# A change to a kernel

A Trainium2 kernel in raw Bass. Each change is traced through the code before it is run; then its result is given, and at the end why.

## The inputs

From the reference program:

~~~python
kernel_name = 'mk_dlrm_tower_d1_rec_r8_82cdd1'
~~~

The reference program's inputs, by name, type and shape:

~~~text
r_dense_x: float32 [2048, 128]
ids: int32 [2048, 26]
tbl_0: float32 [1250, 128]
tbl_1: float32 [1250, 128]
tbl_2: float32 [1250, 128]
tbl_3: float32 [12500, 128]
tbl_4: float32 [1250, 128]
tbl_5: float32 [12500, 128]
tbl_6: float32 [1000, 128]
tbl_7: float32 [125000, 128]
tbl_8: float32 [12500, 128]
tbl_9: float32 [12500, 128]
tbl_10: float32 [12500, 128]
tbl_11: float32 [1000, 128]
tbl_12: float32 [1000, 128]
tbl_13: float32 [1250, 128]
tbl_14: float32 [1000, 128]
tbl_15: float32 [1000, 128]
tbl_16: float32 [12500, 128]
tbl_17: float32 [1000, 128]
tbl_18: float32 [12500, 128]
tbl_19: float32 [12500, 128]
tbl_20: float32 [1250, 128]
tbl_21: float32 [1000, 128]
tbl_22: float32 [1250, 128]
tbl_23: float32 [1250, 128]
tbl_24: float32 [1000, 128]
tbl_25: float32 [1000, 128]
W_top1: float32 [479, 512]
b_top1: float32 [512]
W_top2: float32 [512, 256]
b_top2: float32 [256]
W_top3: float32 [256, 1]
~~~

## The kernel

This version passes the check below. Lines that stand in the diff are not repeated here, as marked.

~~~python
from contextlib import ExitStack
import concourse.bass as bass
import numpy as np
from concourse import mybir
B, D, F = 2048, 128, 27
SIZES = [1250, 1250, 1250, 12500, 1250, 12500, 1000, 125000, 12500, 12500, 12500, 1000, 1000,
         1250, 1000, 1000, 12500, 1000, 12500, 12500, 1250, 1000, 1250, 1250, 1000, 1000]
P = 128
NB, TL, Q, G = 8, 2, 4, 32
C = B // NB
ROWS = 125
NT = 10
RESIDENT = sorted(range(26), key=lambda f: SIZES[f])[:NT]
# ... lines 14 to 20 stand in the diff
STAGES, UNIT = 5, 8 * D
TABLE_UNITS = [(j, c, min(8, CHUNKS[j] - c)) for j in range(NT) for c in range(0, CHUNKS[j], 8)]
UNITS_UPTO = [sum(1 for u in TABLE_UNITS if u[0] <= j) for j in range(NT)]
NU = len(TABLE_UNITS)
W_UNITS = 3
IDB = 5
H1, H2 = 512, 256
PAIRS = F * (F - 1) // 2
# ... lines 29 to 34 stand in the diff
    return flat
def w1_order():
    def row(a, b):
# ... lines 38 to 45 stand in the diff
    with ExitStack() as ctx:
        def sb(name, shape, dt=fp32):
            return ctx.enter_context(nc.sbuf_tensor(name, shape, dt))
        def ps(name, shape, dt=fp32):
            return ctx.enter_context(nc.psum_tensor(name, shape, dt))
        def sem(name):
            return ctx.enter_context(nc.semaphore(name))
        ident = sb("ident", [P, P])
        ones = sb("ones", [P, 1])
        rowid = {n: sb(f"rowid{n}", [P, n]) for n in sorted(set(CHUNKS))}
        ids_all = sb("ids_all", [P, NB, TL, NG], i32)
# ... lines 57 to 63 stand in the diff
        zc = sb("zc", [P, F, TL * G])
# ... lines 65 to 71 stand in the diff
        dense_hi, dense_lo = (sb(n, [P, C], f32r) for n in ("dense_hi", "dense_lo"))
# ... lines 73 to 111 stand in the diff
        unit_loaded = [sem(f"unit_loaded{i}") for i in range(STAGES)]
        weights_loaded = sem("weights_loaded")
        hi_ready = sem("hi_ready")
        lo_ready = sem("lo_ready")
        onehot_ready = sem("onehot_ready")
        onehot_used = sem("onehot_used")
        picked_copied = sem("picked_copied")
        rows_transposed, transposed_copied = sem("rows_transposed"), sem("transposed_copied")
        products_ready, products_copied = sem("products_ready"), sem("products_copied")
        dense_hi_ready, dense_lo_ready = sem("dense_hi_ready"), sem("dense_lo_ready")
        z_hi_ready, z_lo_ready = ([sem(f"{n}{k}") for k in range(ZC)] for n in ("z_hi_ready", "z_lo_ready"))
# ... lines 123 to 129 stand in the diff
        l3_full, y_ready = sem("l3_full"), sem("y_ready")
        y_stored = sem("y_stored")
        PAIR = NT // 2
        TU = (NG + 3) // 4
        TSIZE = [min(4, NG - 4 * u) for u in range(TU)]
        GS = 16
# ... lines 136 to 163 stand in the diff
        @block.sync
        def _(sp):
            def load_dense(b):
                sp.dma_start(dense_x[:, :], dense_t[:, bass.ds(b * C, C)]).then_inc(dense_loaded, 16)
            def load_idb(b, j):
                sp.dma_start(idb[:, j % IDB, :], col_ids[j, bass.ds(b * C, C)].partition_broadcast(P)).then_inc(idb_loaded[j % IDB], 16)
            def stage_free(i):
                if i >= STAGES:
                    sp.wait_ge(hi_ready, i - STAGES + 1)
                    sp.wait_ge(lo_ready, i - STAGES + 1)
            def load_unit(i):
                j, c, n = TABLE_UNITS[i]
                stage_free(i)
                src = tables[RESIDENT[j]].rearrange("(p c) d -> p (c d)", c=CHUNKS[j])
                for rows_ in (slice(0, 112), slice(112, ROWS)):
                    sp.dma_start(stage[rows_, i % STAGES, 0:n * D],
                                 src[rows_, c * D:(c + n) * D]).then_inc(unit_loaded[i % STAGES], 16)
            sp.dma_start(ids_all[:, 0, :, :], row_ids[:, 0]).then_inc(ids0_loaded, 16)
            load_idb(0, 0)
            load_unit(0)
            for j in range(1, IDB):
                load_idb(0, j)
                load_unit(j)
            load_dense(0)
            sp.dma_start(ids_all[:, 1:NB, :, :], row_ids[:, 1:NB]).then_inc(ids_loaded, 16)
# ... lines 189 to 209 stand in the diff
                sp.dma_start(y[bass.ds(b * C, C), :].rearrange("s o -> o s"), ys[:, :]).then_inc(y_stored, 16)
            def exchange(b):
# ... lines 212 to 217 stand in the diff
                    sp.wait_ge(products_copied, g_use(b, t, GU - 1) + 1)
                    first, n = (t * G, G) if last_block(b) else (0, TL * G)
                    for q in range(Q):
                        c = q * TL * G + first
                        sp.dma_start(scratch.rearrange("(i j) c -> i j c", j=F)[:, :, c:c + n],
                                     zc[32 * q:32 * q + F, :, first:first + n]).then_inc(scratch_written, 16)
                sp.wait_ge(scratch_written, (b + (TL if last_block(b) else 1)) * Q * 16)
                base = scratch[0:1, :].offset
                for k in range(ZC):
                    n = min(ZI, F - 1 - ZI * k)
                    src = bass.AP(scratch.tensor, base + (28 * ZI * k + 1) * C, [[28 * C, n], [C, ZD], [1, C]])
                    sp.dma_start(z[0:n * ZD, k, :], src).then_inc(z_loaded[k], 16)
                src = bass.AP(scratch.tensor, base + 14 * C, [[28 * C, ZD], [1, C]])
# ... lines 231 to 241 stand in the diff
                sp.wait_ge(dense_hi_ready, b)
                sp.wait_ge(dense_lo_ready, b)
                load_dense(b)
            early_idb(1)
            next_dense(1)
            exchange(0)
            with sp.Fori(1, NB - 1) as b:
                late_idb(b)
                early_idb(b + 1)
                next_dense(b + 1)
                exchange(b)
                store_y(b - 1)
            late_idb(NB - 1)
            exchange(NB - 1)
            store_y(NB - 2)
            store_y(NB - 1)
            sp.wait_ge(y_stored, NB * 16)
        @block.gpsimd
        def _(pool):
            def gather(b, t):
                for k, f in enumerate(GATHERED):
                    if k % 4 == 0 and b > 0:
                        pool.wait_ge(rows_transposed, (b - 1) * TL * TU + t * TU + k // 4 + 1)
                    pool.indirect_dma_start(
                        out=rows[:, t, k, :], out_offset=None, in_=tables[f],
                        in_offset=bass.IndirectOffsetOnAxis(ap=ids_all[:, b, t, k:k + 1], axis=0),
                    ).then_inc(gathered[t][k // 4], 16)
            pool.memset(ident[:, :], 0.0).then_inc(memset_done, 1)
            for n in rowid:
                pool.iota(rowid[n][:, :], pattern=[[1, n]], base=0, channel_multiplier=n,
                          allow_small_or_imprecise_dtypes=True).then_inc(consts_ready, 1)
            pool.wait_ge(memset_done, 1)
            pool.affine_select(out=ident[:, :], in_=ident[:, :], compare_op=ALU.not_equal, fill=1.0,
                               base=0, pattern=[[-1, P]], channel_multiplier=1).then_inc(consts_ready, 1)
            pool.wait_ge(ids0_loaded, 16)
            for t in range(TL):
                gather(0, t)
            pool.wait_ge(ids_loaded, 16)
            for b in range(1, NB):
                for t in range(TL):
                    gather(b, t)
        @block.tensor
        def _(pe):
            def pick_rows(b, j):
                if j == 0 and not early(b, 1):
                    pe.wait_ge(picked_copied, b * PAIR)
                if j == 0 and not early(b, 2):
                    pe.wait_ge(y_ready, b - 1)
                if j % 2 == 0 and j >= 4:
                    pe.wait_ge(picked_copied, b * PAIR + j // 2 - 1)
                if early(b, 1):
# ... lines 293 to 304 stand in the diff
                if not early(n, 2):
                    pe.wait_ge(transposed_copied, n - 1)
                for f in range(4 * u, 4 * u + TSIZE[u]):
# ... lines 308 to 376 stand in the diff
                                                start=(i == 0), stop=(i == H2 // P - 1))
                else:
                    pe.wait_ge(terms_ready, b + 1)
                    nc.tensor.matmul(l3_bank[:, 0:C], ones_r[:, :], terms_lo[:, :], start=True, stop=False)
                    last = nc.tensor.matmul(l3_bank[:, 0:C], ones_r[:, :], terms_hi[:, :], start=False, stop=True)
                last.then_inc(l3_full, 1)
            pe.wait_ge(banks_cleared, len(gram))
# ... lines 384 to 422 stand in the diff
                    last = nc.scalar.copy(out, src[:, :, :, t, :, :])
                last.then_inc(picked_copied, 1)
            def copy_transposed(b, t, u):
                act.wait_ge(rows_transposed, (b * TL + t) * TU + u + 1)
                nf = TSIZE[u]
                nc.scalar.copy(feature(t, NT + 4 * u, nf),
                               ring_t[(t * TU + u) % 2][:, 0:nf * P].rearrange("d (f s e) -> d f s e", f=nf, e=2)).then_inc(transposed_copied, 1)
            def table_hi(i):
                j, c, n = TABLE_UNITS[i]
                act.wait_ge(unit_loaded[i % STAGES], 32 * (i // STAGES + 1))
                nc.scalar.copy(tab_hi[0:ROWS, FIRST[j] + c:FIRST[j] + c + n, :].rearrange("p c d -> p (c d)"),
                               stage[0:ROWS, i % STAGES, 0:n * D]).then_inc(hi_ready, 1)
            def weight_hi(part):
                i = NU + part
# ... lines 437 to 459 stand in the diff
                for k in range(ZC):
                    act.wait_ge(z_loaded[k], (b + 1) * ZDMAS[k] * 16)
                    nc.scalar.copy(z_hi[0:ZROWS, k, :], z[0:ZROWS, k, :]).then_inc(z_hi_ready[k], 1)
            def round_dense(b):
                act.wait_ge(dense_loaded, (b + 1) * 16)
# ... lines 465 to 479 stand in the diff
                if not early(b, 1):
                    act.wait_ge(y_stored, b * 16)
                nc.scalar.copy(ys[0:1, :], l3_bank[:, 0:C]).then_inc(y_ready, 1)
            def copy_dense(b):
                act.wait_ge(dense_loaded, (b + 1) * 16)
                if not early(b, 1):
                    act.wait_ge(products_ready, b * TL * GU)
# ... lines 487 to 505 stand in the diff
                    step(0, i - 1)
            round_dense(0)
# ... lines 508 to 549 stand in the diff
                                        ALU.subtract).then_inc(dense_lo_ready, 1)
            def round_z(b, k):
                dve.wait_ge(z_loaded[k], (b + 1) * ZDMAS[k] * 16)
                nc.vector.tensor_copy(z_hi[0:ZROWS, k, :], z[0:ZROWS, k, :]).then_inc(z_hi_ready[k], 1)
            def z_rest(b, k):
# ... lines 555 to 570 stand in the diff
                dve.wait_ge(h2_scaled, b + 1)
                nc.vector.scalar_tensor_tensor(h2[:, 0, :], h2[:, 1, :], w3s[:, 1:2], h2[:, 0, :],
                                               ALU.mult, ALU.add).then_inc(h2_summed, 1)
                dve.wait_ge(h2_summed, b + 1)
                nc.vector.tensor_copy(terms_hi[:, :], h2[:, 0, :]).then_inc(terms_hi_ready, 1)
                dve.wait_ge(terms_hi_ready, b + 1)
                nc.vector.tensor_tensor(terms_lo[:, :], h2[:, 0, :], terms_hi[:, :].bitcast(fp32),
                                        ALU.subtract).then_inc(terms_ready, 1)
            def table_lo(i):
                j, c, n = TABLE_UNITS[i]
                dve.wait_ge(hi_ready, i + 1)
                hi, lo = (x[0:ROWS, FIRST[j] + c:FIRST[j] + c + n, :].rearrange("p c d -> p (c d)") for x in (tab_hi, tab_lo))
                nc.vector.tensor_tensor(lo, stage[0:ROWS, i % STAGES, 0:n * D], hi.bitcast(fp32), ALU.subtract).then_inc(lo_ready, 1)
            def weight_lo(part):
                i = NU + part
# ... lines 586 to 592 stand in the diff
                    w2_parts = (x[:, :, :].rearrange("p k n -> p (k n)") for x in (w2_lo, w2_hi))
                    last = nc.vector.tensor_tensor(next(w2_parts), stage[:, i % STAGES, :], next(w2_parts).bitcast(fp32), ALU.subtract)
                last.then_inc(lo_ready, 1)
            for bank in gram:
                nc.vector.memset(bank[:, :], 0.0).then_inc(banks_cleared, 1)
            nc.vector.memset(ones[:, :], 1.0).then_inc(ones_set, 1)
# ... lines 599 to 604 stand in the diff
                table_lo(i)
                if 1 <= i < NT:
                    compare_table(0, i)
# ... lines 608 to 642 stand in the diff
    nc = _bacc.Bacc("TRN2", target_bir_lowering=False, num_devices=1)
    arrays, args = {}, {}
    def give(name, a):
        a = np.ascontiguousarray(a)
        arrays[f"in_{name}"] = a
        args[name] = nc.dram_tensor(f"in_{name}", a.shape, mybir.dt.from_np(a.dtype), kind="ExternalInput").ap()
        return args[name]
    tables = [give(f"tbl_{f}", inputs[f"tbl_{f}"]) for f in range(26)]
    dense_t = give("r_dense_x", np.asarray(inputs["r_dense_x"]).T)
# ... lines 652 to 661 stand in the diff
~~~

## The check

Each version is built for the chip and then run in the instruction-level simulator with its race detector on. The run must end, and the outputs must be finite and agree with the reference within bounds. A version can fail by a data race, a semaphore race, a deadlock, NaN or inf, wrong values, a read of memory that it has not written, or a refusal by the build. The simulator fills memory that was never written with NaN and refuses most reads of bytes that still belong to an earlier tile.

## Change 1, to the kernel above

~~~diff
--- before.py
+++ after.py
@@ -14,7 +14,7 @@
 CHUNKS = [SIZES[f] // ROWS for f in RESIDENT]
 FIRST = [sum(CHUNKS[:j]) for j in range(NT + 1)]
 KCH = FIRST[NT]
-SLOTS = 16
+WIDE = 4
 GATHERED = [f for f in range(26) if f not in RESIDENT]
 NG = len(GATHERED)
 ORDER = RESIDENT + GATHERED + [26]
@@ -29,6 +29,7 @@
 ZI, ZD = 9, 13
 ZROWS = ZI * ZD
 ZC = PAIRS // ZROWS
+KROWS = [ZROWS] * (ZC - 1) + [ZROWS + 1, D]
 def pair_rows():
     flat = [28 * i + d for i in range(F - 1) for d in range(1, ZD + 1)]
     flat += [28 * i + 14 for i in range(PAIRS - len(flat))]
@@ -38,8 +39,8 @@
         a, b = min(a, b), max(a, b)
         return a * (F - 1) - a * (a - 1) // 2 + b - a - 1
     rows = [row(ORDER[r // F], ORDER[r % F]) for r in pair_rows()]
-    return np.array(rows + list(range(PAIRS, PAIRS + D)))
-def build(nc, dense_t, row_ids, col_ids, tables, w1, b1, w2, b2, w3, y):
+    return np.array(rows)
+def build(nc, dense_t, row_ids, col_ids, tables, w1, w2, b2, w3, y):
     fp32, f32r, i32 = mybir.dt.float32, mybir.dt.float32r, mybir.dt.int32
     ALU, ACT = mybir.AluOpType, mybir.ActivationFunctionType
     scratch = nc.dram_tensor("scratch", (F * F, C), fp32, kind="Internal").ap()
@@ -57,7 +58,7 @@
         idb = sb("idb", [P, IDB, C], i32)
         tab_hi = sb("tab_hi", [P, KCH, D], f32r)
         tab_lo = sb("tab_lo", [P, KCH, D], f32r)
-        onehot = sb("onehot", [P, SLOTS, C], f32r)
+        onehot = sb("onehot", [P, 18, C], f32r)
         rows = sb("rows", [P, TL, NG, D])
         dense_x = sb("dense_x", [P, C])
         et = sb("et", [P, TL, P // 2, F, 2])
@@ -65,7 +66,6 @@
         shared = nc.sbuf_base
         z = sb("z", [P, ZC, C])
         z_hi, z_lo = (sb(n, [P, ZC, C], f32r) for n in ("z_hi", "z_lo"))
-        h1 = sb("h1", [P, 2, C])
         h1_hi, h1_lo = (sb(n, [P, H1 // P, C], f32r) for n in ("h1_hi", "h1_lo"))
         h2 = sb("h2", [P, H2 // P, C])
         stage = nc.alloc_sbuf_tensor_at("stage", [P, STAGES, UNIT], fp32, offset=shared)
@@ -73,39 +73,40 @@
         w1_hi, w1_lo = (sb(n, [P, ZC + 1, H1], f32r) for n in ("w1_hi", "w1_lo"))
         w2_hi, w2_lo = (sb(n, [P, H1 // P, H2], f32r) for n in ("w2_hi", "w2_lo"))
         w3s = sb("w3s", [P, H2 // P])
-        b1s = sb("b1s", [P, H1 // P])
         b2s = sb("b2s", [P, H2 // P])
         terms_hi, terms_lo = (sb(n, [P, C], f32r) for n in ("terms_hi", "terms_lo"))
         ones_r = sb("ones_r", [P, 1], f32r)
         ys = sb("ys", [1, C])
         ring_t = [ps(f"ring_t{i}", [P, 512]) for i in range(2)]
         ring_m = [ps(f"ring_m{i}", [P, 512]) for i in range(2)]
-        gram = [ps(f"gram{i}", [P, 512]) for i in range(4)]
+        gram = [ps(f"gram{i}", [P, 512]) for i in range(2)]
+        mlp = ps("mlp", [P, 512])
+        numbers = ps("numbers", [P, sum(rowid), WIDE])
         l3_bank = ring_m[0][0:1, :]
-        def g_bank(k):
-            return gram[k]
         def last_block(b):
             return isinstance(b, int) and b == NB - 1
         L1_UNITS, L2_UNITS = H1 // P, H2 // P
-        def h1_parts(b):
-            return [[o] for o in range(L1_UNITS)] if at_end(b) else [[0, 1], [2, 3]]
-        def at_end(b):
-            return isinstance(b, int) and b >= NB - 2
         def l1_out(b, o):
-            if at_end(b):
-                banks = [g_bank(2), g_bank(3), *ring_t] if last_block(b) else [*ring_t, *ring_m]
-                return banks[o][:, 0:C]
-            return g_bank(2 + o // 2)[:, (o % 2) * C:(o % 2 + 1) * C]
+            banks = [*gram, *ring_t] if last_block(b) else [*gram, *gram]
+            return banks[o][:, 0:C]
         def l2_out(b, o):
-            if at_end(b):
-                banks = [ring_m[1], g_bank(0)] if last_block(b) else [g_bank(0), g_bank(1)]
-                return banks[o][:, 0:C]
-            return ring_m[1][:, o * C:(o + 1) * C]
+            if last_block(b):
+                return [ring_m[1], mlp][o][:, 0:C]
+            return mlp[:, o * C:(o + 1) * C]
+        def unit_slots(i):
+            j, c, n = TABLE_UNITS[i]
+            first = 16 if c else 8 * (j % 2)
+            return onehot[0:ROWS, first:first + n, :]
+        def unit_used_before(b, i):
+            if i >= 2 and i < NT:
+                return b * NU + i - 1
+            return (b - 1) * NU + (i if i >= NT else NT - 2 + i) + 1
         def feature(t, slot, n=1):
             return et[:, t, :, slot:slot + n, :].rearrange("d s f e -> d f s e")
         memset_done = sem("memset_done")
         consts_ready = sem("consts_ready")
         banks_cleared, ones_rounded = sem("banks_cleared"), sem("ones_rounded")
+        numbers_ready, bias_row_ready = sem("numbers_ready"), sem("bias_row_ready")
         ids0_loaded, ids_loaded = sem("ids0_loaded"), sem("ids_loaded")
         idb_loaded = [sem(f"idb_loaded{i}") for i in range(IDB)]
         dense_loaded, dense_copied = sem("dense_loaded"), sem("dense_copied")
@@ -123,7 +124,7 @@
         h1_hi_ready, h1_lo_ready = sem("h1_hi_ready"), sem("h1_lo_ready")
         scratch_written = sem("scratch_written")
         z_loaded = [sem(f"z_loaded{k}") for k in range(ZC)]
-        l1_full, h1_ready = sem("l1_full"), sem("h1_ready")
+        l1_full = sem("l1_full")
         ones_set, h2_summed, terms_hi_ready = sem("ones_set"), sem("h2_summed"), sem("terms_hi_ready")
         h2_scaled, terms_ready = sem("h2_scaled"), sem("terms_ready")
         l2_full, h2_ready = sem("l2_full"), sem("h2_ready")
@@ -136,28 +137,17 @@
         GU = G // GS
         ZDMAS = [1, 1, 2]
         STEPS = NT
-        L1_STEP = 7
+        L1_STEP, Z_STEP = 6, 5
+        TURNS = {1: (0, 0), 2: (0, 1), 3: (0, 2), 4: (0, 3), 5: (1, 0), 6: (1, 1), 7: (1, 2), 8: (1, 3)}
         gathered = [[sem(f"gathered{t}_{u}") for u in range(TU)] for t in range(TL)]
         def transposed(b, t):
             return (b * TL + t + 1) * TU
-        def picked_before_mlp_ends(b):
-            return NB * PAIR if isinstance(b, int) else (b + 2) * PAIR
         def g_use(b, t, u):
             return b * (TL * GU) + t * GU + u
         def early(n, depth):
             return isinstance(n, int) and n < depth
-        def mlp_inside(b):
-            return not (early(b, 1) or last_block(b))
-        def onehot_free(b, k):
-            if k >= SLOTS:
-                return b * KCH + k - SLOTS + 1
-            return (b - 1) * KCH + range(k, KCH, SLOTS)[-1] + 1
-        def turns0(j):
-            return {3: [0], 5: [1], 7: [2], 9: [3]}.get(j, [])
-        def turns1(t, u):
-            return {(0, 1): [0, 1], (1, 0): [2, 3]}.get((t, u), [])
         def products_in(t, u):
-            return g_bank(2 * t + u)[:, 0:GS * F].rearrange("p (s j) -> p j s", j=F)
+            return gram[u][:, 0:GS * F].rearrange("p (s j) -> p j s", j=F)
         def products_out(t, u):
             return zc[:, :, t * G + GS * u:t * G + GS * (u + 1)]
         block = ctx.enter_context(nc.Block())
@@ -189,21 +179,22 @@
             for i in range(IDB, NU):
                 load_unit(i)
                 if i < NT:
-                    sp.wait_ge(onehot_ready, FIRST[i - IDB + 1])
+                    sp.wait_ge(onehot_ready, UNITS_UPTO[i - IDB])
                     load_idb(0, i)
+            row = 0
             for i in (NU, NU + 1):
                 stage_free(i)
                 for k in (2 * (i - NU), 2 * (i - NU) + 1):
-                    n = ZROWS if k < ZC else D
+                    n = KROWS[k]
                     sp.dma_start(stage[0:n, i % STAGES, (k % 2) * H1:(k % 2 + 1) * H1],
-                                 w1[k * ZROWS:k * ZROWS + n]).then_inc(unit_loaded[i % STAGES], 16)
+                                 w1[row:row + n]).then_inc(unit_loaded[i % STAGES], 16)
+                    row += n
             i = NU + 2
             stage_free(i)
             for k in range(2):
                 sp.dma_start(stage[:, i % STAGES, k * 2 * H2:(k + 1) * 2 * H2].rearrange("p (k n) -> p k n", n=H2),
                              w2.rearrange("(k p) n -> p k n", p=P)[:, 2 * k:2 * k + 2, :]).then_inc(unit_loaded[i % STAGES], 16)
             sp.dma_start(w3s[:, :], w3).then_inc(weights_loaded, 16)
-            sp.dma_start(b1s[:, :], b1).then_inc(weights_loaded, 16)
             sp.dma_start(b2s[:, :], b2).then_inc(weights_loaded, 16)
             def store_y(b):
                 sp.wait_ge(y_ready, b + 1)
@@ -212,6 +203,7 @@
                 if early(b, 1):
                     sp.wait_ge(hi_ready, NU + W_UNITS)
                     sp.wait_ge(lo_ready, NU + W_UNITS)
+                    sp.wait_ge(bias_row_ready, 2)
                 else:
                     sp.wait_ge(z_lo_ready[ZC - 1], b)
                 for t in range(TL) if last_block(b) else [TL - 1]:
@@ -231,11 +223,11 @@
                 sp.dma_start(z[ZROWS - ZD:ZROWS, ZC - 1, :], src).then_inc(z_loaded[ZC - 1], 16)
             def early_idb(b):
                 for j in range(IDB):
-                    sp.wait_ge(onehot_ready, (b - 1) * KCH + FIRST[NT - IDB + j + 1])
+                    sp.wait_ge(onehot_ready, (b - 1) * NU + UNITS_UPTO[NT - IDB + j])
                     load_idb(b, j)
             def late_idb(b):
                 for j in range(IDB, NT):
-                    sp.wait_ge(onehot_ready, b * KCH + FIRST[j - IDB + 1])
+                    sp.wait_ge(onehot_ready, b * NU + UNITS_UPTO[j - IDB])
                     load_idb(b, j)
             def next_dense(b):
                 sp.wait_ge(dense_copied, b)
@@ -293,12 +285,16 @@
                     pe.wait_ge(hi_ready, UNITS_UPTO[j])
                     pe.wait_ge(lo_ready, UNITS_UPTO[j])
                 out = ring_m[(j // 2) % 2][:, (j % 2) * C:(j % 2 + 1) * C]
-                for k in range(FIRST[j], FIRST[j + 1]):
-                    pe.wait_ge(onehot_ready, b * KCH + k + 1)
-                    chosen = onehot[0:ROWS, k % SLOTS, :]
-                    nc.tensor.matmul(out, tab_hi[0:ROWS, k, :], chosen, start=(k == FIRST[j]), stop=False)
-                    nc.tensor.matmul(out, tab_lo[0:ROWS, k, :], chosen,
-                                     start=False, stop=(k == FIRST[j + 1] - 1)).then_inc(onehot_used, 1)
+                for i, (unit, c, n) in enumerate(TABLE_UNITS):
+                    if unit != j:
+                        continue
+                    pe.wait_ge(onehot_ready, b * NU + i + 1)
+                    chosen = unit_slots(i)
+                    for k in range(c, c + n):
+                        nc.tensor.matmul(out, tab_hi[0:ROWS, FIRST[j] + k, :], chosen[:, k - c, :], start=(k == 0), stop=False)
+                        last = nc.tensor.matmul(out, tab_lo[0:ROWS, FIRST[j] + k, :], chosen[:, k - c, :],
+                                                start=False, stop=(k == CHUNKS[j] - 1))
+                    last.then_inc(onehot_used, 1)
             def transpose_rows(b, t, u):
                 pe.wait_ge(gathered[t][u], (b + 1) * TSIZE[u] * 16)
                 n = (b * TL + t) * TU + u
@@ -308,69 +304,59 @@
                     last = nc.tensor.transpose(ring_t[(t * TU + u) % 2][:, (f % 4) * P:(f % 4 + 1) * P],
                                                rows[:, t, f, :], ident[:, :])
                 last.then_inc(rows_transposed, 1)
-            def products(b, t):
-                if t == 0:
-                    pe.wait_ge(transposed_copied, transposed(b, 0))
+            def products(b, t, u):
+                pe.wait_ge(transposed_copied, transposed(b, t))
+                if (t, u) == (0, 0):
                     pe.wait_ge(picked_copied, (b + 1) * PAIR)
                     pe.wait_ge(dense_copied, b + 1)
-                for u in range(GU):
-                    for v in turns1(t, u):
-                        transpose_rows(b, 1, v)
-                    if t == 1 and u == 0:
-                        pe.wait_ge(transposed_copied, transposed(b, 1))
-                    if not early(b, 1):
-                        pe.wait_ge(products_copied, g_use(b - 1, t, u) + 1)
-                    if mlp_inside(b):
-                        if (t, u) == (0, 1):
-                            layer2(b - 1)
-                        if (t, u) == (1, 0):
-                            pe.wait_ge(h1_ready, b * L1_UNITS)
-                            layer3(b - 1)
-                    for k in range(GS):
-                        for q in range(Q):
-                            s = q * G + GS * u + k
-                            one = et[:, t, s // 2, :, s % 2]
-                            last = nc.tensor.matmul(g_bank(2 * t + u)[32 * q:32 * q + F, k * F:(k + 1) * F],
-                                                    one, one[:, 0:F], start=True, stop=True)
-                    last.then_inc(products_ready, 1)
+                if t == 1:
+                    pe.wait_ge(products_copied, g_use(b, 0, u) + 1)
+                elif not early(b, 1):
+                    pe.wait_ge(products_copied, g_use(b - 1, 1, u) + 1)
+                    pe.wait_ge(h1_lo_ready, (b - 1) * L1_UNITS + 3 + u)
+                for k in range(GS):
+                    for q in range(Q):
+                        s = q * G + GS * u + k
+                        one = et[:, t, s // 2, :, s % 2]
+                        last = nc.tensor.matmul(gram[u][32 * q:32 * q + F, k * F:(k + 1) * F],
+                                                one, one[:, 0:F], start=True, stop=True)
+                last.then_inc(products_ready, 1)
             def times(out, w_hi, w_lo, x_hi, x_lo, start, stop):
                 nc.tensor.matmul(out, w_hi, x_lo, start=start, stop=False)
                 nc.tensor.matmul(out, w_lo, x_hi, start=False, stop=False)
                 return nc.tensor.matmul(out, w_hi, x_hi, start=False, stop=stop)
             def wait_for_layer1(b):
                 pe.wait_ge(lo_ready, NU + W_UNITS)
+                pe.wait_ge(bias_row_ready, 2)
                 pe.wait_ge(dense_lo_ready, b + 1)
-                if isinstance(b, int) and b == NB - 2:
-                    pe.wait_ge(transposed_copied, transposed(NB - 1, TL - 1))
-                else:
-                    pe.wait_ge(products_copied, (b + 1) * TL * GU)
+                pe.wait_ge(products_copied, (b + 1) * TL * GU)
             def layer1(b, o, i):
                 k = (i - 1) % (ZC + 1)
-                n, cols = ZROWS if k < ZC else D, slice(o * P, (o + 1) * P)
+                n, cols = KROWS[k], slice(o * P, (o + 1) * P)
                 if o == 0 and k < ZC:
                     pe.wait_ge(z_lo_ready[k], b + 1)
+                if o >= 2 and i == 0 and not last_block(b):
+                    pe.wait_ge(h1_lo_ready, b * L1_UNITS + o - 1)
                 x_hi, x_lo = (z_hi[0:n, k, :], z_lo[0:n, k, :]) if k < ZC else (dense_hi[:, :], dense_lo[:, :])
                 last = times(l1_out(b, o), w1_hi[0:n, k, cols], w1_lo[0:n, k, cols], x_hi, x_lo, i == 0, i == ZC)
                 if i == ZC:
                     last.then_inc(l1_full, 1)
             def layer2(b):
-                pe.wait_ge(picked_copied, picked_before_mlp_ends(b))
-                if at_end(b):
-                    pe.wait_ge(products_copied, NB * TL * GU)
                 terms = [(o, i) for o in range(H2 // P) for i in range(H1 // P)]
-                if at_end(b):
+                if last_block(b):
                     terms.sort(key=lambda term: term[1])
-                ends = {part[0]: part[-1] for part in h1_parts(b)}
+                elif not early(b, 1):
+                    pe.wait_ge(h2_ready, b * L2_UNITS)
                 for o, i in terms:
-                    if o == 0 and i in ends:
-                        pe.wait_ge(h1_lo_ready, b * L1_UNITS + ends[i] + 1)
+                    if o == 0:
+                        pe.wait_ge(h1_lo_ready, b * L1_UNITS + i + 1)
                     cols = slice(o * P, (o + 1) * P)
                     last = times(l2_out(b, o), w2_hi[:, i, cols], w2_lo[:, i, cols],
                                  h1_hi[:, i, :], h1_lo[:, i, :], i == 0, i == H1 // P - 1)
                     if i == H1 // P - 1:
                         last.then_inc(l2_full, 1)
             def layer3(b):
-                if isinstance(b, int):
+                if last_block(b):
                     for i in range(H2 // P):
                         pe.wait_ge(h2_ready, b * L2_UNITS + i + 1)
                         last = nc.tensor.matmul(l3_bank[:, 0:C], w3s[:, i:i + 1], h2[:, i, :],
@@ -384,39 +370,39 @@
             pe.wait_ge(ones_rounded, 1)
             pe.wait_ge(consts_ready, 1 + len(rowid))
             def one_block(b):
+                behind = not early(b, 1)
                 for j in range(STEPS):
-                    for u in turns0(j):
-                        transpose_rows(b, 0, u)
+                    if j in TURNS:
+                        transpose_rows(b, *TURNS[j])
                     pick_rows(b, j)
-                    if j in (L1_STEP, L1_STEP + 1) and mlp_inside(b):
+                    if behind and j >= L1_STEP:
                         if j == L1_STEP:
                             wait_for_layer1(b - 1)
-                        for o in (2 * (j - L1_STEP), 2 * (j - L1_STEP) + 1):
-                            for i in range(ZC + 1):
-                                layer1(b - 1, o, i)
-                for t in range(TL):
-                    products(b, t)
+                        for i in range(ZC + 1):
+                            layer1(b - 1, j - L1_STEP, i)
+                products(b, 0, 0)
+                if behind:
+                    layer2(b - 1)
+                products(b, 0, 1)
+                products(b, 1, 0)
+                if behind:
+                    layer3(b - 1)
+                products(b, 1, 1)
             one_block(0)
-            pe.wait_ge(weights_loaded, 3 * 16)
+            pe.wait_ge(weights_loaded, 2 * 16)
             with pe.Fori(1, NB - 1) as b:
                 one_block(b)
             one_block(NB - 1)
-            wait_for_layer1(NB - 2)
-            for o in range(H1 // P):
-                for i in range(ZC + 1):
-                    layer1(NB - 2, o, i)
-            layer2(NB - 2)
             wait_for_layer1(NB - 1)
             for i in range(ZC + 1):
                 for o in range(H1 // P):
                     layer1(NB - 1, o, i)
-            layer3(NB - 2)
             layer2(NB - 1)
             layer3(NB - 1)
         @block.scalar
         def _(act):
             def copy_picked(b, jj):
-                act.wait_ge(onehot_used, b * KCH + FIRST[2 * jj + 2])
+                act.wait_ge(onehot_used, b * NU + UNITS_UPTO[2 * jj + 1])
                 src = ring_m[jj % 2][:, :].rearrange("d (h q t g e) -> d h q t g e", h=2, q=Q, t=TL, e=2)
                 for t in range(TL):
                     out = et[:, t, :, 2 * jj:2 * jj + 2, :].rearrange("d (q g) f e -> d f q g e", q=Q)
@@ -437,23 +423,16 @@
                 act.wait_ge(unit_loaded[i % STAGES], 32 * (i // STAGES + 1))
                 if part < 2:
                     for c in (2 * part, 2 * part + 1):
-                        n = ZROWS if c < ZC else D
+                        n = KROWS[c]
                         last = nc.scalar.copy(w1_hi[0:n, c, :], stage[0:n, i % STAGES, (c % 2) * H1:(c % 2 + 1) * H1])
                 else:
                     last = nc.scalar.copy(w2_hi[:, :, :].rearrange("p k n -> p (k n)"), stage[:, i % STAGES, :])
                 last.then_inc(hi_ready, 1)
-            def copy_products(b, t):
-                if t == 0 and not early(b, 1):
+            def copy_products(b, t, u):
+                if (t, u) == (0, 0) and not early(b, 1):
                     act.wait_ge(scratch_written, b * Q * 16)
-                for u in range(GU):
-                    for v in turns1(t, u):
-                        copy_transposed(b, 1, v)
-                    if (t, u) == (0, 1) and mlp_inside(b):
-                        relu2(b - 1)
-                    if (t, u) == (1, 0) and mlp_inside(b):
-                        copy_y(b - 1)
-                    act.wait_ge(products_ready, g_use(b, t, u) + 1)
-                    nc.scalar.copy(products_out(t, u), products_in(t, u)).then_inc(products_copied, 1)
+                act.wait_ge(products_ready, g_use(b, t, u) + 1)
+                nc.scalar.copy(products_out(t, u), products_in(t, u)).then_inc(products_copied, 1)
             def round_z(b):
                 if not early(b, 1):
                     act.wait_ge(l1_full, b * L1_UNITS)
@@ -465,15 +444,14 @@
                 if not early(b, 1):
                     act.wait_ge(l1_full, b * L1_UNITS)
                 nc.scalar.copy(dense_hi[:, :], dense_x[:, :]).then_inc(dense_hi_ready, 1)
-            def relu1(b, part):
-                act.wait_ge(l1_full, b * L1_UNITS + part[-1] + 1)
-                if not (part[0] == 0 and early(b, 1)):
-                    act.wait_ge(h1_lo_ready, b * L1_UNITS + part[-1] + 1 - 2)
-                for o in part:
-                    nc.scalar.activation(h1[:, o % 2, :], l1_out(b, o), ACT.Relu, bias=b1s[:, o:o + 1]).then_inc(h1_ready, 1)
+            def relu1(b, o):
+                act.wait_ge(l1_full, b * L1_UNITS + o + 1)
+                if o == 0 and not early(b, 1):
+                    act.wait_ge(l2_full, b * L2_UNITS)
+                nc.scalar.activation(h1_hi[:, o, :], l1_out(b, o), ACT.Relu).then_inc(h1_hi_ready, 1)
             def relu2(b):
                 for o in range(L2_UNITS):
-                    act.wait_ge(l2_full, b * L2_UNITS + (o + 1 if at_end(b) else L2_UNITS))
+                    act.wait_ge(l2_full, b * L2_UNITS + (o + 1 if last_block(b) else L2_UNITS))
                     nc.scalar.activation(h2[:, o, :], l2_out(b, o), ACT.Relu, bias=b2s[:, o:o + 1]).then_inc(h2_ready, 1)
             def copy_y(b):
                 act.wait_ge(l3_full, b + 1)
@@ -487,19 +465,30 @@
                 nc.scalar.copy(et[:, :, :, F - 1, :].rearrange("d t (q g) e -> d q t g e", q=Q),
                                dense_x[:, :].rearrange("d (q t g e) -> d q t g e", q=Q, t=TL, e=2)).then_inc(dense_copied, 1)
             def step(b, j):
+                behind = not early(b, 1)
+                if j > L1_STEP and behind:
+                    relu1(b - 1, j - L1_STEP - 1)
                 if j == 2:
                     copy_dense(b)
-                for u in turns0(j):
-                    copy_transposed(b, 0, u)
-                if j == L1_STEP - 1 and not early(b, 1):
+                if j in TURNS:
+                    copy_transposed(b, *TURNS[j])
+                if j == Z_STEP and behind:
                     round_z(b - 1)
-                if j == L1_STEP + 1 and mlp_inside(b):
-                    relu1(b - 1, [0, 1])
-                if j == L1_STEP + 2 and mlp_inside(b):
-                    relu1(b - 1, [2, 3])
-                    round_dense(b)
                 if j % 2 == 1:
                     copy_picked(b, j // 2)
+            def finish(b):
+                behind = not early(b, 1)
+                if behind:
+                    relu1(b - 1, L1_UNITS - 1)
+                    round_dense(b)
+                copy_products(b, 0, 0)
+                if behind:
+                    relu2(b - 1)
+                copy_products(b, 0, 1)
+                copy_products(b, 1, 0)
+                if behind:
+                    copy_y(b - 1)
+                copy_products(b, 1, 1)
             for i in range(NU):
                 table_hi(i)
                 if 1 <= i <= NT - 1:
@@ -508,42 +497,37 @@
             step(0, NT - 1)
             for part in range(W_UNITS):
                 weight_hi(part)
-            for t in range(TL):
-                copy_products(0, t)
-            act.wait_ge(weights_loaded, 3 * 16)
-            def rest_of_block(b):
+            finish(0)
+            act.wait_ge(weights_loaded, 2 * 16)
+            with act.Fori(1, NB - 1) as b:
                 for j in range(STEPS):
                     step(b, j)
-                for t in range(TL):
-                    copy_products(b, t)
-            with act.Fori(1, NB - 1) as b:
-                rest_of_block(b)
-            rest_of_block(NB - 1)
-            for b in (NB - 2, NB - 1):
-                for part in h1_parts(b):
-                    relu1(b, part)
-                if b == NB - 1:
-                    copy_y(NB - 2)
-                relu2(b)
+                finish(b)
+            for j in range(STEPS):
+                step(NB - 1, j)
+            finish(NB - 1)
+            for o in range(L1_UNITS):
+                relu1(NB - 1, o)
+            relu2(NB - 1)
             copy_y(NB - 1)
         @block.vector
         def _(dve):
-            def compare(b, k):
-                j = next(j for j in range(NT) if k < FIRST[j + 1])
-                if k == FIRST[j]:
+            def compare(b, i):
+                j, c, n = TABLE_UNITS[i]
+                if c == 0:
                     dve.wait_ge(idb_loaded[j % IDB], (b * (NT // IDB) + j // IDB + 1) * 16)
-                if k >= SLOTS or not early(b, 1):
-                    dve.wait_ge(onehot_used, onehot_free(b, k))
-                c = k - FIRST[j]
-                nc.vector.tensor_scalar(onehot[0:ROWS, k % SLOTS, :], idb[0:ROWS, j % IDB, :],
-                                        rowid[CHUNKS[j]][0:ROWS, c:c + 1], None, ALU.is_equal).then_inc(onehot_ready, 1)
+                if 2 <= i < NT or not early(b, 1):
+                    dve.wait_ge(onehot_used, unit_used_before(b, i))
+                first = sum(m for m in rowid if m < CHUNKS[j]) + c
+                shape = [ROWS, n, C // WIDE, WIDE]
+                ids = idb[0:ROWS, j % IDB, :].rearrange("p (o s r) -> p o s r", o=1, r=WIDE).broadcast_to(shape)
+                row = numbers[0:ROWS, first:first + n, :].unsqueeze(2).broadcast_to(shape)
+                nc.vector.tensor_tensor(unit_slots(i).rearrange("p n (s r) -> p n s r", r=WIDE), ids, row,
+                                        ALU.is_equal).then_inc(onehot_ready, 1)
             def compare_table(b, j):
-                for k in range(FIRST[j], FIRST[j + 1]):
-                    compare(b, k)
-            def round_dense(b):
-                dve.wait_ge(dense_loaded, (b + 1) * 16)
-                dve.wait_ge(l1_full, b * L1_UNITS)
-                nc.vector.tensor_copy(dense_hi[:, :], dense_x[:, :]).then_inc(dense_hi_ready, 1)
+                for i in range(NU):
+                    if TABLE_UNITS[i][0] == j:
+                        compare(b, i)
             def dense_rest(b):
                 dve.wait_ge(dense_hi_ready, b + 1)
                 nc.vector.tensor_tensor(dense_lo[:, :], dense_x[:, :], dense_hi[:, :].bitcast(fp32),
@@ -555,16 +539,10 @@
                 dve.wait_ge(z_hi_ready[k], b + 1)
                 nc.vector.tensor_tensor(z_lo[0:ZROWS, k, :], z[0:ZROWS, k, :], z_hi[0:ZROWS, k, :].bitcast(fp32),
                                         ALU.subtract).then_inc(z_lo_ready[k], 1)
-            def split_h1(b, part):
-                dve.wait_ge(h1_ready, b * L1_UNITS + part[-1] + 1)
-                if part[0] == 0 and not early(b, 1):
-                    dve.wait_ge(l2_full, b * L2_UNITS)
-                first, n = part[0], len(part)
-                src = h1[:, first % 2:first % 2 + n, :].rearrange("p k c -> p (k c)")
-                hi, lo = (x[:, first:first + n, :].rearrange("p k c -> p (k c)") for x in (h1_hi, h1_lo))
-                nc.vector.tensor_copy(hi, src).then_inc(h1_hi_ready, n)
-                dve.wait_ge(h1_hi_ready, b * L1_UNITS + part[-1] + 1)
-                nc.vector.tensor_tensor(lo, src, hi.bitcast(fp32), ALU.subtract).then_inc(h1_lo_ready, n)
+            def h1_rest(b, o):
+                dve.wait_ge(h1_hi_ready, b * L1_UNITS + o + 1)
+                nc.vector.scalar_tensor_tensor(h1_lo[:, o, :], l1_out(b, o), 0.0, h1_hi[:, o, :].bitcast(fp32),
+                                               ALU.max, ALU.subtract).then_inc(h1_lo_ready, 1)
             def layer3_terms(b):
                 dve.wait_ge(h2_ready, (b + 1) * L2_UNITS)
                 nc.vector.tensor_scalar(h2[:, 0, :], h2[:, 0, :], w3s[:, 0:1], None, ALU.mult).then_inc(h2_scaled, 1)
@@ -586,7 +564,7 @@
                 dve.wait_ge(hi_ready, i + 1)
                 if part < 2:
                     for c in (2 * part, 2 * part + 1):
-                        n = ZROWS if c < ZC else D
+                        n = KROWS[c]
                         last = nc.vector.tensor_tensor(w1_lo[0:n, c, :], stage[0:n, i % STAGES, (c % 2) * H1:(c % 2 + 1) * H1],
                                                        w1_hi[0:n, c, :].bitcast(fp32), ALU.subtract)
                 else:
@@ -599,6 +577,11 @@
             dve.wait_ge(ones_set, 1)
             nc.vector.tensor_copy(ones_r[:, :], ones[:, :]).then_inc(ones_rounded, 1)
             dve.wait_ge(consts_ready, 1 + len(rowid))
+            for n in rowid:
+                first = sum(m for m in rowid if m < n)
+                nc.vector.tensor_copy(numbers[:, first:first + n, :],
+                                      rowid[n][:, :].unsqueeze(2).broadcast_to([P, n, WIDE])).then_inc(numbers_ready, 1)
+            dve.wait_ge(numbers_ready, len(rowid))
             for i in range(NU):
                 if i == 0:
                     compare_table(0, 0)
@@ -608,35 +591,35 @@
             dense_rest(0)
             for part in range(W_UNITS):
                 weight_lo(part)
-            for k in range(SLOTS):
-                compare(1, k)
+            nc.vector.memset(z_hi[:, ZC - 1, :].bitcast(fp32), 1.0).then_inc(bias_row_ready, 1)
+            nc.vector.memset(z_lo[:, ZC - 1, :].bitcast(fp32), 0.0).then_inc(bias_row_ready, 1)
+            compare_table(1, 0)
+            compare_table(1, 1)
             def rest_of_block(b, ahead):
                 for j in range(2, NT):
                     compare_table(b, j)
-                    if j == L1_STEP + 1:
+                    if j == L1_STEP:
                         for k in range(ZC):
                             z_rest(b - 1, k)
-                if mlp_inside(b):
-                    split_h1(b - 1, [0, 1])
-                    split_h1(b - 1, [2, 3])
-                    dense_rest(b)
-                for k in range(SLOTS) if ahead else []:
-                    compare(b + 1, k)
-                    if k == SLOTS // 2:
-                        layer3_terms(b - 1)
-            dve.wait_ge(weights_loaded, 3 * 16)
+                    if j >= L1_STEP + 2:
+                        h1_rest(b - 1, j - L1_STEP - 2)
+                if ahead:
+                    compare_table(b + 1, 0)
+                h1_rest(b - 1, 2)
+                if ahead:
+                    compare_table(b + 1, 1)
+                h1_rest(b - 1, 3)
+                dense_rest(b)
+                layer3_terms(b - 1)
+            dve.wait_ge(weights_loaded, 2 * 16)
             with dve.Fori(1, NB - 1) as b:
                 rest_of_block(b, True)
             rest_of_block(NB - 1, False)
-            for b in (NB - 2, NB - 1):
-                if b == NB - 1:
-                    round_dense(b)
-                    dense_rest(b)
-                    for k in range(ZC):
-                        round_z(b, k)
-                        z_rest(b, k)
-                for part in h1_parts(b):
-                    split_h1(b, part)
+            for k in range(ZC):
+                round_z(NB - 1, k)
+                z_rest(NB - 1, k)
+            for o in range(L1_UNITS):
+                h1_rest(NB - 1, o)
 def kernel(**inputs):
     import concourse.bacc as _bacc
     from concourse.bass_utils import run_bass_kernel_spmd as _run
@@ -652,10 +635,11 @@
     ids = np.asarray(inputs["ids"])
     row_ids = give("row_ids", ids[:, GATHERED].reshape(NB, Q, TL, G, NG).transpose(1, 3, 0, 2, 4).reshape(P, NB, TL, NG))
     col_ids = give("col_ids", ids[:, RESIDENT].T)
-    w1 = give("W_top1", np.asarray(inputs["W_top1"])[w1_order()])
+    w1, b1 = np.asarray(inputs["W_top1"]), np.asarray(inputs["b_top1"])
+    w1 = give("W_top1", np.concatenate([w1[w1_order()], b1.reshape(1, -1), w1[PAIRS:]]))
     w2 = give("W_top2", inputs["W_top2"])
-    b1, b2, w3 = (give(n, np.asarray(inputs[n]).reshape(-1, P).T) for n in ("b_top1", "b_top2", "W_top3"))
+    b2, w3 = (give(n, np.asarray(inputs[n]).reshape(-1, P).T) for n in ("b_top2", "W_top3"))
     y = nc.dram_tensor("out_y", (B, 1), mybir.dt.float32, kind="ExternalOutput").ap()
-    build(nc, dense_t, row_ids, col_ids, tables, w1, b1, w2, b2, w3, y)
+    build(nc, dense_t, row_ids, col_ids, tables, w1, w2, b2, w3, y)
     r = _run(nc, [arrays], core_ids=[0])
     return r.results[0]["out_y"]
~~~

### Trace

**Step 1. Hunks in order.**
- `SLOTS` gives way to `WIDE = 4`, and `KROWS` is new.
- `w1_order` loses its dense rows, and `build` loses `b1`.
- `onehot` grows from 16 to 18 slots. `h1` and `b1s` go.
- PSUM: `gram` drops from 4 banks to 2, and `mlp` and `numbers` are added. `l1_out` and `l2_out` are rewritten; `unit_slots` and `unit_used_before` are added.
- Semaphores: `numbers_ready` and `bias_row_ready` are added, `h1_ready` removed. `onehot_ready` and `onehot_used` now count units.
- Sync: the idb waits count units, w1 is loaded by running row, `weights_loaded` totals 32, and `exchange(0)` waits on `bias_row_ready`.
- PE: `TURNS`, `products(b, t, u)`, and the MLP moved inside every block.
- ACT: `relu1` writes `h1_hi` directly; `finish` is new.
- DVE: the compare covers a whole unit; `h1_rest`, the bias-row memsets and a new order.
- Host: the b1 row is placed between the pair rows and the dense rows of w1.

**Step 2. Constants.** Nine tables have 1000 rows (8 chunks), and the tenth resident has 1250 (10 chunks). `TABLE_UNITS` is units 0..8 = (j,0,8), 9 = (9,0,8), 10 = (9,8,2). So NU = 11 and `UNITS_UPTO` = 1..9, 11. NG = 16, TU = 4. `rowid` keys are 8 and 10, sum 18.

**Step 3. Space.** PSUM: 2+2+2+1 full banks plus `numbers` at 18·4·4 = 288 B, within eight banks. SBUF: `onehot` +2048 B, `h1` −2048, `b1s` −16, so no net growth.

The overlay needs care. From `shared`: `z`, `z_hi`, `z_lo` 9216 B, `h1_hi`/`h1_lo` 8192, `h2` 2048, total 19456. `stage` is 5·4096 = 20480. It was covered by 21504 before; now its last 1024 B reach past `h2`, onto `dense_hi` (256·4 = 1024 B) if the placed allocation does not advance the base. Does `dense_hi` then clobber live staging? Those bytes are slot 4, used by units 4 and 9 only; weights 11, 12, 13 take slots 1, 2, 3. `dense_hi` is first written by `round_dense(0)`, after `step(0, 9)`. There `copy_picked(0, 4)` waits `onehot_used` ≥ 11, and PE reached that only past `pe.wait_ge(lo_ready, UNITS_UPTO[j])` = 11. Unit 9's last read, `table_lo(9)`, has therefore completed. The overlap is harmless.

**Step 4. Bias row.** `KROWS` = 117, 117, 118, 128, and the host array is 351+1+128 = 480 rows; the `row += n` loads match. Row 117 of `z_hi` chunk 2 is 1.0 and of `z_lo` is 0; `round_z` and `z_rest` write rows 0:117 only, so it persists. The memsets hit bytes 5120–6144 (slot 1, unit 11) and 8192–9216 (slot 2, unit 12). They follow `weight_lo(2)`, which waited `hi_ready` ≥ 14, so ACT's reads are over, and DVE's own reads are earlier in its FIFO. PE waits `bias_row_ready, 2`; ACT's `round_z(0)` is ordered through `exchange(0)`. The memset goes through `.bitcast(fp32)` into a tensor that a float32r matmul reads. The value 1.0 needs no rounding; whether the build demands a float32r writer, the Trainium skill does not say.

**Step 5. Compare operands.** `ids` is SBUF int32 and `row` is PSUM fp32: one PSUM tensor input, the most VectorE may take according to the Trainium skill's PSUM page. Each pattern has three free dimensions, [n, 64, 4]. `first` is 0 for 8-chunk tables, 8 for unit 9 and 16 for unit 10, and `rowid[n]` holds p·n+c, matching the `(p c)` layout. `numbers` is filled by two copies, and `dve.wait_ge(numbers_ready, len(rowid))` stands before the first compare. Values below 1250 are exact in fp32.

**Step 6. Slot reuse.** Units alternate between slots 0–7 and 8–15; unit 10 has 16–17. Unit i in 2..9 waits b·11+i−1, which means unit i−2 was consumed. Unit 0 of b+1 waits b·11+9 (unit 8), and unit 1 waits b·11+10 (unit 9). Unit 10 waits b·11, its previous use. For idb, early load j waits for table 5+j and late load j for table j−5. All agree with the order of increments.

**Step 7. Gram banks.** Could layer 1 overwrite products, or the reverse? `wait_for_layer1(b-1)` needs `products_copied` ≥ b·4, so both banks are free. Outputs o=2 and 3 wait `h1_lo_ready` for o=0 and 1; DVE reads after ACT, so both readers are done. `products(b,0,u)` waits (b−1)·4+3+u, covering o=2 or 3, and t=1 waits the copy of t=0. ACT's `relu1(o+1)` is in the other bank from `h1_rest(o)`. Partitions 27..31 of each quadrant are initialised by the memsets of `gram`.

**Step 8. Other banks.** In `mlp`, o=0 finishes before o=1's start clears bits, and o=0's data stay. The next `layer2` waits `h2_ready`. At the end, layer 1 of block 7 uses gram0/1 and ring_t0/1; `products(7,1,·)` already waited all transposed copies. `layer2(7)` uses ring_m[1], freed by `picked_copied`, and `mlp`, freed because `layer3(6)` waited `terms_ready`, which follows `h2_ready` 14. `layer3(b-1)` uses ring_m[0] after `products(b,0,0)` waited `picked_copied`; the next pick waits `y_ready`.

**Step 9. Does a cycle arise?** Middle block b=3. DVE: compares 2..7, `z_rest`, compare 8, `h1_rest(0)`, compare 9, `h1_rest(1)`, next table 0, `h1_rest(2)`, next table 1, `h1_rest(3)`.
- Compare 8 needs pick 6, which precedes `layer1(0)` on PE.
- `h1_rest(0)` needs ACT step 7's `relu1(0)`, hence `layer1(0)` and `z_lo_ready`, already given.
- Compare 9 needs pick 7, after `layer1(0)`. `h1_rest(1)` needs `layer1(1)`, also after pick 7.
- Next table 0 needs pick 8; `h1_rest(2)` needs `layer1(2)`, gated by `h1_lo` of o=0. Next table 1 needs unit 9, ahead of `layer1(3)`.

Each demand looks backwards. SP's `early_idb(b+1)` waits on compares that need only z of b−1, from the earlier iteration. `dense_rest(b)` follows `round_dense(b)` in `finish`, and no step of it needs `exchange(b)`. Block 0: compare i needs pick i−2, and ACT's steps trail by one; this runs through too.

**Step 10. Remaining reuse.** `relu1(b,0)` waits `l2_full` b·2 before overwriting `h1_hi`. `h2` is rewritten only after `layer2(b)`, which follows `layer3(b-1)` and its `terms_ready`; the same chain protects `terms_hi`. `dense_hi` waits `l1_full` b·4. `weights_loaded` is waited at its full 32. `h1_rest` has one PSUM input and computes max(x,0) − hi, the right residual with the bias already inside x.

**Step 11. Forecast.** No race, cycle or wrong index was found. The riskiest new access is the overlay's tail on `dense_hi`, closed by `pe.wait_ge(lo_ready, UNITS_UPTO[j])` through `copy_picked(0, 4)`. What remains is the build's view of the bitcast memset and the broadcast operands, which the printed lines do not contradict. A pass is expected.

Verdict before the run: it passes the check (chance of passing: 75 in 100).

### Result

The version read memory that it had not written, or went out of bounds.

~~~text
RuntimeError: Attempt to read data for sbuf tensor stage_49 (id: 25) accessed memory that's potentially conflicting with
  - dense_hi (line 49, 
~~~

## Trying a fix

The message names a read of `stage` over bytes shared with `dense_hi`; it is cut after "line 49". Removing `h1` shrank the tensors from `shared` through `h2` from 21504 to 19456 B, while `stage` needs 20480. The last 1024 B of slot 4 are therefore `dense_hi`. On ACT, `round_dense(0)` stands before `step(0, NT - 1)`, not after it as step 3 says. The last wait of `copy_picked` before it is `onehot_used` 8, which does not imply that `table_lo(9)` has read slot 4, so that read can meet the write of `dense_hi`. One repair is to put 1024 B that are written late under the tail. `ys` is such a tensor: `copy_y(0)` follows `round_z(0)`, `exchange(0)` and `lo_ready` at `NU + W_UNITS`. Moving it costs no space.

~~~diff
--- before.py
+++ after.py
@@ -69,4 +69,5 @@
         h1_hi, h1_lo = (sb(n, [P, H1 // P, C], f32r) for n in ("h1_hi", "h1_lo"))
         h2 = sb("h2", [P, H2 // P, C])
+        ys = sb("ys", [1, C])
         stage = nc.alloc_sbuf_tensor_at("stage", [P, STAGES, UNIT], fp32, offset=shared)
         dense_hi, dense_lo = (sb(n, [P, C], f32r) for n in ("dense_hi", "dense_lo"))
@@ -77,5 +78,4 @@
         terms_hi, terms_lo = (sb(n, [P, C], f32r) for n in ("terms_hi", "terms_lo"))
         ones_r = sb("ones_r", [P, 1], f32r)
-        ys = sb("ys", [1, C])
         ring_t = [ps(f"ring_t{i}", [P, 512]) for i in range(2)]
         ring_m = [ps(f"ring_m{i}", [P, 512]) for i in range(2)]
~~~

With `ys` behind `h2`, the overlaid range is 19456 + 1024 = 20480 B, exactly the size of `stage`, so `dense_hi` starts past it. The allocator reserves the bytes of `ys` on every partition, and the total stays the same. The exact fit leaves no slack, but every size involved is a multiple of 32 B. A later fault in the new order of layer 1, hidden by the early stop, remains the main risk. Chance of passing: 84 in 100.

The patched version failed with a data race.

~~~text
RaceCondition: Single-core race (core 0)
WRITE(z_hi) without proper synchronization with prior op READ(stage_49) which is DVE instruction #30, but this WRITE is only synchronized with DVE instructions through #28.
Prior Instruction I-3378 : DVE TensorTensor wait:S[hi_ready]>=12 out=[dt.float32r@w1_lo_set:[[2048, 117], [1, 512]]] in=[dt.float32@stage_49_set+1024:[[5120, 117], [1, 512]], dt.float32@w1_hi_set:[[2048, 117], [1, 512]]] op=AluOpType.subtract 
Current Instruction I-3385 : DVE Memset out=[dt.float32@z_hi_set+512:[[768, 128], [1, 256]]] mode=Const constant=1065353216  update:S[bias_row_ready]++1
~~~

### A second try, on top of the first

The run shows the first fault gone: the refused read at `dense_hi` no longer appears, and a race that it hid now shows. DVE #30 is the `weight_lo(0)` subtraction for chunk 0, which reads `stage_49` from element 1024, slot 1. The current instruction is the memset of `z_hi` chunk 2 to 1.0, whose bytes 5120 to 6144 from `shared` lie in slot 1. Since that subtraction only the `hi_ready` waits of `weight_lo` stand between, and they do not show that DVE has finished its own read; the message gives #28 as the limit. Step 4 relied on FIFO order. The change added both memsets without a wait, and the one of `z_lo` covers bytes 8192 to 9216 in slot 2, read by `weight_lo(1)`. A wait for `lo_ready` at `NU + W_UNITS` in front of them covers both.

~~~diff
--- before.py
+++ after.py
@@ -592,4 +592,5 @@
             for part in range(W_UNITS):
                 weight_lo(part)
+            dve.wait_ge(lo_ready, NU + W_UNITS)
             nc.vector.memset(z_hi[:, ZC - 1, :].bitcast(fp32), 1.0).then_inc(bias_row_ready, 1)
             nc.vector.memset(z_lo[:, ZC - 1, :].bitcast(fp32), 0.0).then_inc(bias_row_ready, 1)
~~~

`lo_ready` reaches 14 when the last `weight_lo` subtraction completes, after every DVE read of `stage`, so both memsets become ordered. All 14 increments come from instructions already issued on DVE, so the wait cannot block for good. Later writes over `stage` are ordered through SP, ACT or PE waits. The remaining risk is another unordered pair in the blocks that have not yet run, or wrong values; retracing the printed reuse finds none. Chance of passing: 83 in 100.

The patched version passed the check.

The run confirms that both patches together pass: the exact fit of 20480 bytes is enough, and one wait orders both memsets. It shows nothing about a chip, since the patched version was not run on one. The patch cures both faults and keeps the whole change. It makes the memsets wait for the last `weight_lo` subtraction and leaves no slack behind `stage`. The printed code shows no other place to mend.

## Why change 1 failed

A tensor placed at a fixed offset is ordered against its neighbours by waits or explicit drains, not by its placement. `stage` does not reserve its own length, and before the change `h1` kept `dense_hi` beyond its end.

The second fault has the same rule within one engine: issue order is not completion, so under this check a write over bytes that a compute instruction of the engine has just read needs a wait that shows that this read has completed, or an explicit drain. Before the change DVE wrote nothing there so early.

A chip could be harmed by the first (not run): with `dense_hi` written early, part of `tab_lo` for table 9 could be computed from dense values.

The trace in hindsight. Step 3 found the exact overlap and then closed it wrongly. It states that `dense_hi` is "first written by `round_dense(0)`, after `step(0, 9)`", but the printed code has the reverse order. The chain from the wait in `copy_picked(0, 4)` to `lo_ready` 11 is right, yet it comes after the write that it was meant to guard. Step 11 repeats the false closure.

Step 4 leans on "earlier in its FIFO" for memsets over bytes that DVE has just read. The Trainium skill's VectorE page says that the drain does not make a same-engine read-after-write safe, so queue order alone is weak ground. This pair is a write after a read, and for it the evidence is the race detector's refusal; what a chip would do with it was not tried.

Step 9 also misplaces `z_rest`: `L1_STEP` is now 6, so DVE issues it after compare 6 and before compare 7. Its finding of no cycle still holds: `z_rest` waits for `round_z` in ACT's step 5, which needs no compare of this block after compare 6, and compares 7 and 8 need only picks 5 and 6.

To carry over. When a buffer is removed, resized or moved in a region that a fixed-offset tensor overlays, add up the region again, and for each newly overlaid tensor, and each new write into the region, find the first write in printed program order and the waits or explicit drains ahead of it that cover every engine's last read or write of those bytes, the writing engine's own included.
